# A change to a kernel

A Trainium2 kernel in raw Bass. Each change is traced through the code before it is run; then its result is given, and at the end why.

## The inputs

From the reference program:

~~~python
kernel_name = 'mk_sandwich_d4_jaxref_r8_0198a7'
~~~

The reference program's inputs, by name, type and shape:

~~~text
L0_attn_x: float32 [8, 256, 128]
L0_attn_w_q: float32 [128, 1024]
L0_attn_w_k: float32 [128, 1024]
L0_attn_w_v: float32 [128, 2048]
L0_attn_w_a: float32 [128, 16]
L0_attn_w_b: float32 [128, 16]
L0_attn_w_g: float32 [128, 2048]
L0_attn_w_out: float32 [2048, 128]
L0_attn_A_log: float32 [16]
L0_attn_dt_bias: float32 [16]
L0_attn_conv_q: float32 [1024, 4]
L0_attn_conv_k: float32 [1024, 4]
L0_attn_conv_v: float32 [2048, 4]
L0_attn_norm_w: float32 [128]
L0_ffn_wqkv: float32 [2, 128, 1536]
L0_ffn_q_scale: float32 [2, 64]
L0_ffn_k_scale: float32 [2, 64]
L0_ffn_wo: float32 [2, 512, 128]
L0_ffn_ln_g: float32 [2, 128]
L0_ffn_ln_b: float32 [2, 128]
L0_ffn_w1: float32 [2, 128, 682]
L0_ffn_b1: float32 [2, 682]
L0_ffn_w2: float32 [2, 341, 128]
L0_ffn_b2: float32 [2, 128]
L1_attn_W1_q: float32 [64, 256]
L1_attn_W2_q: float32 [64, 256]
L1_attn_W1_k: float32 [64, 128]
L1_attn_W2_k: float32 [64, 128]
L1_attn_Wv: float32 [128, 128]
L1_attn_bv: float32 [128]
L1_attn_Wo: float32 [128, 128]
L1_attn_bo: float32 [128]
L1_ffn_w1_w: float32 [512, 128]
L1_ffn_w1_s: float32 [512]
L1_ffn_w2_w: float32 [512, 128]
L1_ffn_w2_s: float32 [512]
L1_ffn_h1_w: float32 [512, 512]
L1_ffn_h1_s: float32 [512]
L1_ffn_h2_w: float32 [512, 512]
L1_ffn_h2_s: float32 [512]
L1_ffn_w3_w: float32 [128, 512]
L1_ffn_w3_s: float32 [128]
L2_attn_Wq: float32 [128, 1024]
L2_attn_Wk: float32 [128, 1024]
L2_attn_Wv: float32 [128, 1024]
L2_attn_Wo: float32 [1024, 128]
L2_ffn_gate_W: float32 [128, 8]
L2_ffn_gate_b: float32 [8]
L2_ffn_expert_W: float32 [8, 128, 128]
L2_ffn_expert_b: float32 [8, 128]
L3_attn_ln1_w: float32 [128]
L3_attn_ln1_b: float32 [128]
L3_attn_ln2_w: float32 [128]
L3_attn_ln2_b: float32 [128]
L3_attn_m1_W_in: float32 [512, 128]
L3_attn_m1_conv_w: float32 [256, 4]
L3_attn_m1_conv_b: float32 [256]
L3_attn_m1_W_xp: float32 [136, 256]
L3_attn_m1_W_dt: float32 [256, 8]
L3_attn_m1_dt_b: float32 [256]
L3_attn_m1_A_log: float32 [256, 64]
L3_attn_m1_D: float32 [256]
L3_attn_m1_W_out: float32 [128, 256]
L3_attn_m2_W_in: float32 [512, 128]
L3_attn_m2_conv_w: float32 [256, 4]
L3_attn_m2_conv_b: float32 [256]
L3_attn_m2_W_xp: float32 [136, 256]
L3_attn_m2_W_dt: float32 [256, 8]
L3_attn_m2_dt_b: float32 [256]
L3_attn_m2_A_log: float32 [256, 64]
L3_attn_m2_D: float32 [256]
L3_attn_m2_W_out: float32 [128, 256]
L3_ffn_w_gate: int32 [384, 128]
L3_ffn_w_up: int32 [384, 128]
L3_ffn_w_down: int32 [128, 384]
~~~

## The kernel

This version passes the check below. Parts that the changes do not touch are left out, as marked.

~~~python
from contextlib import ExitStack
import concourse.bass as bass
from concourse import mybir
F32 = mybir.dt.float32
BF16 = mybir.dt.bfloat16
I32 = mybir.dt.int32
ALU = mybir.AluOpType
ACT = mybir.ActivationFunctionType
AXX = mybir.AxisListType.X
P = 128
B, T, D = 8, 256, 128
NT = B * T // P
# ... lines 13 to 15 left out
class Core:
    def __init__(self, nc, dram, ctx):
        self.nc, self.dram, self.parts, self.cleared = nc, dram, 0, []
        sb = lambda name, shape, dt=F32: ctx.enter_context(nc.sbuf_tensor(name, shape, dt))
        self.banks = ctx.enter_context(nc.psum_tensor("banks", [P, 8, 512], F32))
        self.bank = [self.banks[:, i, :] for i in range(8)]
# ... lines 22 to 26 left out
class Part:
# ... lines 28 to 33 left out
    def sb(self, name, shape, dt=F32):
        return self.ctx.enter_context(self.nc.sbuf_tensor(f"{name}_{self.id}", shape, dt))
# ... lines 36 to 48 left out
def across(ap, n):
    return ap.unsqueeze(1).to_broadcast([ap.shape[0], n, *ap.shape[1:]])
# ... lines 51 to 88 left out
def normalise(k, add_y=False, make_ht=True, src=None, affine=None, norm=True, meanwhile=None):
# ... lines 90 to 92 left out
    with Part(k) as p:
# ... lines 94 to 102 left out
        with nc.Block() as block:
# ... lines 104 to 116 left out
            def _(dve):
# ... lines 118 to 127 left out
                if make_ht and norm:
                    layer_norm_steps(nc, dve, src, stats, mv, rstd, var_ready, rstd_ready, r,
                                     lambda t: into_h(src)(t).then_inc(tile_ready, 1))
                    if affine is not None:
                        dve.drain()
                        nc.vector.tensor_tensor(H[:], H[:], across(affine[:, 0, :], NT), ALU.mult)
                        dve.drain()
                        nc.vector.tensor_tensor(H[:], H[:], across(affine[:, 1, :], NT), ALU.add)
# ... lines 136 to 138 left out
            if make_ht:
# ... lines 140 to 150 left out
                def _(act):
                    for g in range(4):
                        act.wait_ge(turned, g + 1)
                        nc.scalar.activation(k.HT[:, 2 * g:2 * g + 2, PAD:PAD + T],
                                             k.bank[g][:].rearrange("p (b t) -> p b t", b=2), ACT.Copy)
                    act.drain()
def ffn_ternary(k, add_y):
# ... lines 158 to 160 left out
    with Part(k) as p:
# ... lines 162 to 180 left out
        with nc.Block() as block:
            @block.tensor
            def _(pe):
                pe.wait_ge(loaded, 48)
                pe.wait_ge(w3_loaded, 32)
                with pe.Fori(0, NCH) as c:
                    x = k.HT[:, bass.ds(c * bpc, bpc), PAD:PAD + T]
# ... lines 188 to 207 left out
            def _(act):
                act.wait_ge(loaded, 48)
                with act.Fori(0, NCH) as c:
# ... lines 211 to 220 left out
            def _(dve):
                dve.sem_inc(out, 1)
                dve.wait_ge(w3_loaded, 32)
                dve.wait_ge(loaded, 48)
                with dve.Fori(0, NCH) as c:
# ... lines 226 to 231 left out
                    nc.vector.tensor_tensor(k.Y[:, bass.ds(c * (CH // P), CH // P), :],
                                            k.bank[0][:].rearrange("p (t d) -> p t d", d=D),
                                            across(s3[:], CH // P), ALU.mult).then_inc(out, 1)
def ffn_int8(k, add_y):
# ... lines 236 to 239 left out
    with Part(k) as p:
# ... lines 241 to 250 left out
        with nc.Block() as block:
            @block.tensor
            def _(pe):
                pe.wait_ge(scaled, 1)
                with pe.Fori(0, NCH) as c:
                    x = k.HT[:, bass.ds(c * bpc, bpc), PAD:PAD + T]
# ... lines 257 to 271 left out
            def _(act):
                with act.Fori(0, NCH) as c:
# ... lines 274 to 277 left out
            def _(dve):
                dve.sem_inc(out, 1)
                dve.wait_ge(loaded, 32)
                nc.vector.tensor_scalar(w[:], wi[:], 1.0 / 127.0, None, ALU.mult).then_inc(scaled, 1)
                with dve.Fori(0, NCH) as c:
# ... lines 283 to 287 left out
                    nc.vector.tensor_copy(k.Y[:, bass.ds(c * (CH // P), CH // P), :],
                                          k.bank[6][:].rearrange("p (t d) -> p t d", d=D)).then_inc(out, 1)
def ffn_experts(k, add_y):
    nc, E, TOPK, EPS, THRES = k.nc, 8, 2, 1e-4, 0.1
    with Part(k) as p:
# ... lines 293 to 296 left out
        S, M, W, V = (p.sb(n, [P, NT, E]) for n in ("score", "mask", "weight", "tmp"))
# ... lines 298 to 309 left out
        with nc.Block() as block:
# ... lines 311 to 314 left out
            def _(pe):
# ... lines 316 to 321 left out
                with pe.Fori(0, B // 2) as bb:
# ... lines 323 to 338 left out
            def _(dve):
                v = nc.vector
                dve.sem_inc(mixed, 4)
                dve.wait_ge(loaded, 80)
                dve.wait_ge(gates, 1)
                v.tensor_tensor(S[:], sc3, across(gb[:], NT), ALU.add)
# ... lines 345 to 359 left out
                for _ in range(TOPK):
# ... lines 361 to 365 left out
                    v.scalar_tensor_tensor(out=V[:], in0=V[:], scalar=-100.0, in1=across(iota[:], NT),
# ... lines 367 to 384 left out
                with dve.Fori(0, B // 2) as bb:
                    v.tensor_copy(xb[:], k.HT[:, bass.ds(bb * 2, 2), PAD:PAD + T]).then_inc(xb_ready, 1)
# ... lines 387 to 408 left out
def flash_attn(k, add_y):
# ... lines 410 to 415 left out
    with Part(k) as p:
# ... lines 417 to 422 left out
        S = p.sb("probs", [P, 2, HG, T])
# ... lines 424 to 438 left out
        def batches(eng, batch):
            with eng.Fori(0, B // 2 - 1) as i:
# ... lines 441 to 451 left out
        with nc.Block() as block:
            @block.tensor
            def _(pe):
# ... lines 455 to 493 left out
                def values(b, slot, u):
# ... lines 495 to 501 left out
                    for h in range(HG):
                        hd = g * HG + h
                        at = h % 2 * 2 + h // 2
                        for kt in range(TPB):
                            i = nc.tensor.matmul(k.bank[6][:, h * DK:(h + 1) * DK], PT[:, s, at * TPB + kt, :],
# ... lines 507 to 546 left out
            def _(act):
                act.sem_inc(pt_ready, 1)
                act.sem_inc(heads_out, 1)
                def read_out(b, slot, n):
                    act.wait_ge(proj, b * 12 + n + 1)
                    nc.scalar.activation(dest(slot, n), k.bank[7], ACT.Copy).then_inc(projected, 1)
                def evacuate(b, u):
                    s = u % 2
                    act.wait_ge(turned, b * NU + u + 3)
                    for h in range(2):
                        i = nc.scalar.activation(PT[:, s, 4 * h:4 * h + 4, :],
                                                 k.bank[4 + h][:].rearrange("p (a q) -> p a q", q=P), ACT.Copy)
                    i.then_inc(pt_ready, 1)
                def out(b, u):
                    g, t = units[u]
                    act.wait_ge(heads, b * NU + u + 1)
                    nc.scalar.activation(O[:, t, g * HG * DK:(g + 1) * HG * DK], k.bank[6][:, 0:HG * DK],
                                         ACT.Copy).then_inc(heads_out, 1)
                def batch(b, slot, behind):
# ... lines 566 to 580 left out
                    for n in range(4):
                        act.wait_ge(o_turned, b * 4 + n + 1)
                        nc.scalar.activation(OT[:, 2 * n:2 * n + 2, :], k.bank[4 + n][:].rearrange("p (c t) -> p c t", t=T),
                                             ACT.Copy).then_inc(ot_ready, 1)
                    act.wait_ge(final, b + 1)
                    nc.scalar.activation(k.Y[:, bass.ds(b * TPB, TPB), :],
                                         k.bank[6][:, 0:TPB * D].rearrange("p (t d) -> p t d", d=D), ACT.Copy).then_inc(done, 1)
# ... lines 588 to 591 left out
            def _(pool):
                pool.sem_inc(weighted, 2)
                with pool.Fori(0, B) as b:
# ... lines 595 to 602 left out
            def _(dve):
                vv = nc.vector
                dve.sem_inc(shifted, 2)
                dve.sem_inc(turned, 2)
                dve.sem_inc(done, 1)
# ... lines 608 to 645 left out
                def load_x(b):
                    vv.tensor_copy(xb[:], k.HT[:, bass.ds(b, 1), PAD:PAD + T].rearrange("p a t -> p (a t)")).then_inc(xb_ready, 1)
# ... lines 648 to 668 left out
def plucker_attn(k, add_y):
# ... lines 670 to 674 left out
    with Part(k) as p:
# ... lines 676 to 685 left out
        E = p.sb("probs", [P, 2, 4, T + P])
# ... lines 687 to 703 left out
        with nc.Block() as block:
            @block.tensor
            def _(pe):
# ... lines 707 to 760 left out
                with pe.Fori(0, B - 1) as b:
# ... lines 762 to 764 left out
            def _(act):
                with act.Fori(0, B) as b:
                    for n in (0, 2):
                        act.wait_ge(turned, b * 4 + n + 1)
                        nc.scalar.activation(qkT[:, n // 2, :, 0:P], k.bank[n].rearrange("p (g t) -> p g t", g=G),
                                             ACT.Copy).then_inc(t_act, 1)
                    for g in range(G):
# ... lines 772 to 775 left out
                        nc.scalar.activation(E[:, s], k.banks[:, 0:4, 0:T + P], ACT.Exp, scale=LC ** -0.5).then_inc(exped, 1)
                    act.wait_ge(o_turned, b + 1)
                    nc.scalar.activation(OT[:], k.bank[7][:, 0:T], ACT.Copy).then_inc(ot_ready, 1)
            @block.gpsimd
            def _(pool):
# ... lines 781 to 785 left out
                with pool.Fori(0, B) as b:
# ... lines 787 to 789 left out
            def _(dve):
# ... lines 791 to 793 left out
                def points(b):
                    vv.tensor_copy(xb[:], k.HT[:, bass.ds(b, 1), PAD - 1:PAD + T].rearrange("p a t -> p (a t)")).then_inc(xb_ready, 1)
# ... lines 796 to 825 left out
                def batch(b, behind):
# ... lines 827 to 833 left out
                    for g, front in enumerate((points, norms, lines, None)):
                        dve.wait_ge(exped, b * G + g + 1)
                        for c in (0, T):
                            at = E[:, g % 2, :, c:c + P]
                            i = vv.tensor_tensor(at, at, across(causal[:], 4), ALU.mult)
# ... lines 839 to 848 left out
                    vv.tensor_tensor(k.Y[:, bass.ds(b * TPB, TPB), :], k.bank[7][:, 256:512].rearrange("p (t d) -> p t d", d=D),
                                     across(bias[:, 1, :], TPB), ALU.add).then_inc(done, 1)
# ... lines 851 to 853 left out
                with dve.Fori(0, B - 1) as b:
# ... lines 855 to 920 left out
def window_attention_layer(k, l, add_y):
    nc, H, DK, HALF = k.nc, 8, 64, 32
    CB, HG, NU, W0, W1 = H * DK // P, 4, 2, P, 192
    with Part(k) as p:
# ... lines 925 to 934 left out
        S = p.sb("scores", [P, 2, HG, W0 + W1])
        E = p.sb("probs", [P, 2, HG, W0 + T])
# ... lines 937 to 961 left out
        with nc.Block() as block:
            @block.tensor
            def _(pe):
# ... lines 965 to 1037 left out
                with pe.Fori(0, B - 1) as b:
# ... lines 1039 to 1041 left out
            def _(act):
                def read_out(b, t):
                    act.wait_ge(q["proj"], b * TPB + t + 1)
                    nc.scalar.activation(raw[:, t], k.banks[:, 4:7, :], ACT.Copy).then_inc(q["read_out"], 1)
                def batch(b, behind):
# ... lines 1047 to 1049 left out
                    nc.scalar.activation(v[:], raw[:, :, 2, :], ACT.Copy).then_inc(q["v_moved"], 1)
                    for n in (0, 2):
                        act.wait_ge(q["turned"], b * 4 + n + 1)
                        nc.scalar.activation(qkT[:, n // 2, :, 0:P], k.bank[n].rearrange("p (c t) -> p c t", c=CB),
                                             ACT.Copy).then_inc(q["t_act"], 1)
# ... lines 1055 to 1068 left out
                    for u in range(NU):
                        for n in (0, 1):
                            act.wait_ge(q["p_turned"], (b * NU + u) * 3 + n + 1)
                            nc.scalar.activation(ET[:, u, 4 * n:4 * n + 4, :], k.bank[TB[u] + n].rearrange("p (a t) -> p a t", t=P),
                                                 ACT.Copy).then_inc(q["pt_act"], 1)
                    act.wait_ge(q["o_turned"], b + 1)
                    for n in range(2):
                        i = nc.scalar.activation(OT[:, 2 * n:2 * n + 2, :], k.bank[n].rearrange("p (c t) -> p c t", t=T), ACT.Copy)
# ... lines 1077 to 1080 left out
                with act.Fori(1, B - 1) as b:
# ... lines 1082 to 1084 left out
            def _(pool):
# ... lines 1086 to 1093 left out
                with pool.Fori(0, B) as b:
# ... lines 1095 to 1098 left out
                    flat = ss[:].rearrange("p t a h -> p (t a h)")
                    g.tensor_tensor(flat, flat, half[:], ALU.pow).then_inc(q["norm_ready"], 1)
                    for t in range(TPB):
                        pool.wait_ge(q["normed"], b * TPB + t + 1)
                        for a in range(2):
                            g.tensor_tensor(qk[:, t, a], qn[:, t, a], across(tab[:, t, a, 0, :], H), ALU.mult).then_inc(q["turned_part"], 1)
            @block.vector
            def _(dve):
                vv = nc.vector
                dve.sem_inc(q["heads_out"], 1)
                dve.sem_inc(q["y_added"], 1)
                dve.wait_ge(q["zeroed"], 1)
                dve.wait_ge(q["loaded"], 80)
                def load_x(b):
                    x = lambda lo, at: k.HT[lo:lo + 64, bass.ds(b, 1), at:at + T].rearrange("p a t -> p (a t)")
# ... lines 1114 to 1131 left out
                def rotated(b):
                    for t in range(TPB):
                        for a in range(2):
                            for lo in (0, HALF):
                                vv.tensor_tensor(qr[:, t, a, :, lo:lo + HALF], qn[:, t, a, :, HALF - lo:DK - lo],
                                                 across(tab[:, t, a, 1, lo:lo + HALF], H), ALU.mult)
# ... lines 1138 to 1164 left out
                def batch(b, behind):
# ... lines 1166 to 1183 left out
                    y = k.Y[:, bass.ds(b * TPB, TPB), :]
# ... lines 1185 to 1191 left out
                with dve.Fori(0, B - 1) as b:
                    batch(b, b + 1)
                batch(B - 1, None)
def window_ffn_layer(k, l):
    nc, KB, CH = k.nc, 3, 512
    NCH, bpc = B * T // CH, CH // T
    with Part(k) as p:
# ... lines 1199 to 1210 left out
        with nc.Block() as block:
            @block.tensor
            def _(pe):
                pe.wait_ge(loaded, 64)
                with pe.Fori(0, NCH) as c:
                    x = k.HT[:, bass.ds(c * bpc, bpc), PAD:PAD + T]
# ... lines 1217 to 1229 left out
            def _(act):
                act.wait_ge(loaded, 64)
                with act.Fori(0, NCH) as c:
# ... lines 1233 to 1236 left out
            def _(dve):
                dve.sem_inc(out, 1)
                dve.wait_ge(loaded, 64)
                nc.vector.tensor_tensor(k.Y[:], k.Y[:], across(b2[:], NT), ALU.add)
                dve.drain()
                with dve.Fori(0, NCH) as c:
# ... lines 1243 to 1247 left out
                    y = k.Y[:, bass.ds(c * (CH // P), CH // P), :]
# ... lines 1249 to 1268 left out
def gated_delta(k, add_y):
# ... lines 1270 to 1275 left out
    with Part(k) as p:
# ... lines 1277 to 1291 left out
        rD, Dm, Ds, A, AT, Pm, PT, Tm, TT = (G2(n) for n in ("g_masked", "decay", "decay_strict", "A", "A_turned",
# ... lines 1293 to 1295 left out
        wdelta, lamq, S = Pm[:, 0], Pm[:, 1], k.H[0:DK, 0:HG, :]
        names = ("xb", "qk", "v", "gate", "rD", "Dps", "Dexp", "Ds", "Dm", "qk_silu", "v_silu", "gate_silu", "ss", "ssr",
                 "qkn", "turned", "qkT", "G", "A0", "A", "P", "APt", "AT", "PTr", "T1", "bv", "gatew",
                 "Yps", "Yp", "Tps", "TTps", "T", "TT", "KS", "R1", "QS", "dps", "delta", "wdelta", "Sps", "S",
                 "Ops", "O", "osq", "osum", "orstd", "y", "yT_ps", "yT", "fin", "done", "through_pe", "through_pool")
        q = {n: p.sem(n) for n in names}
        flat = lambda a: a.rearrange("p h t -> p (h t)")
# ... lines 1303 to 1306 left out
        def pairs(eng, pair):
            def batch(b, before, behind):
                pair(b, 0, before, (b, 1))
                with eng.Fori(1, NG - 1) as hg:
# ... lines 1311 to 1313 left out
            with eng.Fori(1, B - 1) as b:
# ... lines 1315 to 1322 left out
        with nc.Block() as block:
            @block.tensor
            def _(pe):
# ... lines 1326 to 1328 left out
                def project_qk(f, n):
                    u, b, hg, c = f
                    for j in range(4):
                        i = mm(k.bank[4][:, n * 256:(n + 1) * 256], xb[:, c * P + j:c * P + j + P],
                               (wq, wk)[n][:, j, bass.ds(hg * 256, 256)], start=j == 0, stop=j == 3)
                    if n == 1:
                        i.then_inc(q["qk"], 1)
                def project_v(f, taps):
                    u, b, hg, c = f
                    for j in taps:
                        i = mm(k.bank[5], xb[:, c * P + j:c * P + j + P], wv[:, j, bass.ds(hg * 512, 512)],
# ... lines 1340 to 1342 left out
                def project_gate(f):
                    u, b, hg, c = f
                    mm(k.bank[6], xb[:, 3 + c * P:3 + c * P + P], wg[:, bass.ds(hg * 512, 512)],
                       start=True, stop=True).then_inc(q["gate"], 1)
                def decays(f):
                    w("rD", f[0])
                    mm(k.bank[7], tri[:, 0, :], flat(rD[:, f[3]]), start=True, stop=True).then_inc(q["Dps"], 1)
                def turn_qk(f):
# ... lines 1351 to 1353 left out
                    pe.sem_inc(q["through_pe"], 1)
# ... lines 1355 to 1404 left out
                def out(last):
                    u, b, hg, c = last
                    w("yT", u)
                    for h in range(HG):
                        i = mm(k.bank[3][:, 0:D], yT[:, c, h, :], wout[:, bass.ds(hg * HG + h, 1), :].rearrange("p a d -> p (a d)"),
# ... lines 1410 to 1501 left out
            def _(act):
                w = lambda n, u, per=1, j=1: act.wait_ge(q[n], u * per + j)
                def copy(dst, src):
                    return nc.scalar.activation(dst, src, ACT.Copy)
# ... lines 1506 to 1508 left out
                def exp_decays(f):
                    w("Dps", f[0])
                    nc.scalar.activation(flat(Dm[:, f[3]]), k.bank[7], ACT.Exp).then_inc(q["Dexp"], 1)
                def copy_qkT(f):
                    w("turned", f[0])
                    copy(flat(qkT[:, f[3], 0:HG]), k.bank[4][0:DK, :])
                    copy(flat(qkT[:, f[3], HG:]), k.bank[5][0:DK, :]).then_inc(q["qkT"], 1)
                def copy_ap(f):
                    w("APt", f[0])
                    copy(flat(AT[:, f[3]]), k.bank[4]).then_inc(q["AT"], 1)
                    copy(flat(PT[:, f[3]]), k.bank[5]).then_inc(q["PTr"], 1)
                def copy_y(last):
                    u, b, hg, c = last
                    w("yT_ps", u)
                    copy(flat(yT[:, c]), k.bank[3]).then_inc(q["yT"], 1)
                def pair(b, hg, before, behind):
                    for (u, _, _, c), f, last in steps(b, hg, before, behind):
                        for l in range(1, NLEV):
                            if l < LV:
                                w("Tps", u, LV - 1, l)
                                copy(cols(flat(Tm[:, c]), l, 0), packed(1, l)).then_inc(q["T"], 1)
                            w("TTps", u, LV, l)
                            copy(cols(flat(TT[:, c]), l, 1), packed(2, l)).then_inc(q["TT"], 1)
# ... lines 1532 to 1543 left out
                        copy(flat(delta[:, c]), k.bank[0]).then_inc(q["delta"], 1)
# ... lines 1545 to 1547 left out
                        nc.scalar.activation(sq[:, c].rearrange("p h d -> p (h d)"), flat(O[:, c]), ACT.Square).then_inc(q["osq"], 1)
                        if c == 0:
                            w("Sps", b * NG + hg)
                            copy(flat(S), k.bank[3][0:DK, :]).then_inc(q["S"], 1)
# ... lines 1552 to 1561 left out
            def _(pool):
# ... lines 1563 to 1566 left out
                def alone():
                    pool.sem_inc(q["through_pool"], 1)
                def front(f):
                    u, b, hg, c = f
                    col = lambda a: a[:, bass.ds(b * (TPB * H) + hg * HG + c * H, HG)]
                    w("O", u, 1, 1)
                    alone()
                    tt(rD[:, c], across(tri[:, 1, :], HG), over(col(g), P), ALU.mult).then_inc(q["rD"], 1)
                    tt(Ds[:, c], across(tri[:, 1, :], HG), over(col(nbeta), P), ALU.mult)
# ... lines 1576 to 1581 left out
                    tt(Dm[:, c], Dm[:, c], across(tri[:, 2, :], HG), ALU.mult).then_inc(q["Dm"], 1)
# ... lines 1583 to 1586 left out
                    tt(gate[:, c], gate[:, c], across(nw[:], HG), ALU.mult).then_inc(q["gatew"], 1)
                    w("A0", u)
                    tt(A[:, c], A[:, c], across(k.ident[:], HG), ALU.add).then_inc(q["A"], 1)
# ... lines 1590 to 1598 left out
            def _(dve):
# ... lines 1600 to 1605 left out
                vv.tensor_copy(step[:].rearrange("p l c h t -> p (l c h) t"), across(k.ident[:], every))
                dve.drain()
                dve.sem_inc(q["O"], 2)
                def load_x(b):
                    vv.tensor_copy(xb[:], k.HT[:, bass.ds(b, 1), PAD - 3:].rearrange("p a t -> p (a t)")).then_inc(q["xb"], 1)
# ... lines 1611 to 1631 left out
                def level0(f):
                    u, b, hg, c = f
                    w("A", u)
                    tt(Tm[:, c], A[:, c], across(lev0[:, 0, :], HG), ALU.mult)
                    w("AT", u)
                    tt(TT[:, c], AT[:, c], across(lev0[:, 1, :], HG), ALU.mult).then_inc(q["T1"], 1)
# ... lines 1638 to 1646 left out
                def add_y(last):
                    u, b, hg, c = last
                    w("fin", u)
                    y = k.Y[:, bass.ds(b * TPB + c, 1), :].rearrange("p a d -> p (a d)")
                    tt(y, k.bank[3][:, 0:D], y, ALU.add).then_inc(q["done"], 1)
                def pair(b, hg, before, behind):
                    for (u, _, _, c), f, last in steps(b, hg, before, behind):
                        col = lambda a: a[:, bass.ds(b * (TPB * H) + hg * HG + c * H, HG)]
# ... lines 1655 to 1658 left out
                        for l in range(1, NLEV):
                            w("Yps", u, LV, l)
                            tt(cols(flat(step[:, l - 1, c]), l, 0).rearrange("p (h n) s -> p h n s", h=HG),
                               packed(0, l).rearrange("p (h n) s -> p h n s", h=HG),
                               across(lev[:, l - 1, :].rearrange("p (n s) -> p n s", s=1 << l), HG), ALU.mult).then_inc(q["Yp"], 1)
# ... lines 1664 to 1710 left out
def delta_prologue(k, p, m):
    nc, H, TH = k.nc, 16, NT * 16
    wab, al = p.sb("wab", [P, 2 * H]), p.sb("alog_dtbias", [P, 2, H])
    with Part(k) as own:
# ... lines 1715 to 1720 left out
        with nc.Block() as block:
# ... lines 1722 to 1762 left out
            def _(dve):
# ... lines 1764 to 1766 left out
                v.tensor_tensor(z[:], ab[:, :, 0:H], across(al[:, 1, :], NT), ALU.add).then_inc(q["z"], 1)
# ... lines 1768 to 1779 left out
                v.scalar_tensor_tensor(out=g3, in0=z[:], scalar=-1.0, in1=across(al[:, 0, :], NT), op0=ALU.mult,
# ... lines 1781 to 1786 left out
                for n in "qkv":
                    w = m["w" + n]
                    v.tensor_tensor(w[:], w[:], across(wide[n][:], 4), ALU.mult)
                dve.drain()
def lay_out_mamba(i, d, np):
    E, N, R = 2 * D, 64, D // 16
# ... lines 1793 to 1827 left out
def add_norm_to_input(k, p, affine):
# ... lines 1829 to 1832 left out
    with nc.Block() as block:
# ... lines 1834 to 1842 left out
        def _(dve):
# ... lines 1844 to 1847 left out
            nc.vector.tensor_tensor(k.Y[:], k.Y[:], across(affine[:, 0, :], NT), ALU.mult)
            dve.drain()
            nc.vector.tensor_tensor(k.Y[:], k.Y[:], across(affine[:, 1, :], NT), ALU.add)
# ... lines 1851 to 1853 left out
SN, SE = 64, 2
SCH = 512
SNC = B * T // SCH
CPAD = 3
def mamba_memories(p):
    m = {}
    m["xp"] = p.sb("xp_padded", [P, B, CPAD + T])
    m["xc"] = p.sb("xc", [P, SE, B * T])
    m["sz"] = p.sb("silu_z", [P, SE, B * T])
    m["dt"] = p.sb("dt", [P, SE, B * T])
    m["dtx"] = p.sb("dtx", [P, SE, B * T])
    for n in ("hm_b", "hm_c", "lo"):
        m[n] = p.sb("bc_" + n, [P, B * T], BF16)
    m["A"] = p.sb("A", [P, SE, SN])
    m["sel"] = p.sb("selectors", [P, 3, SN], BF16)
    m["self"] = p.sb("selectors_f32", [P, 3, SN])
    m["cw"] = p.sb("conv_and_biases", [P, SE, 7])
    m["wout"] = p.sb("w_out", [P, SE, D])
    return m
def mamba_inputs(k, m, mem):
    nc, R = k.nc, D // 16
    xp, xc, sz, dt, dtx = (mem[n] for n in ("xp", "xc", "sz", "dt", "dtx"))
    cw = mem["cw"]
    with Part(k) as p:
        win, wxp = p.sb("w_in", [P, 4 * P]), p.sb("w_xp", [P, SE, 3 * P + R])
        wdt = p.sb("w_dt", [R, 2 * P])
        dtlo = p.sb("dt_low", [R, B * T])
        en, u = p.sb("exp_minus_abs", [P, SE, B * T]), p.sb("one_plus", [P, SE, B * T])
        hi, mid = p.sb("high", [P, SCH], BF16), p.sb("middle", [P, SCH], BF16)
        r1 = p.sb("rest", [P, SCH])
# ... lines 1884 to 1887 left out
        with nc.Block() as block:
# ... lines 1889 to 1894 left out
            def _(pe):
# ... lines 1896 to 1907 left out
                for c in range(SNC):
                    for n, (lo, w) in enumerate(((0, P), (P, P), (2 * P, P), (3 * P, R))):
                        if c > 1:
                            pe.wait_ge(q["bc_read"], 4 * (c - 2) + n + 1)
                        for e in range(SE):
                            i = nc.tensor.matmul(k.bank[c % 2 * 4 + n][0:w, :], wxp[:, e, lo:lo + w], xc[:, e, c * SCH:(c + 1) * SCH],
                                                 start=e == 0, stop=e == SE - 1)
                        i.then_inc(q["bc"], 1)
                pe.wait_ge(q["dtlo_ready"], SNC)
                for e in range(SE):
                    for c in range(SNC):
                        i = nc.tensor.matmul(k.bank[4 - 4 * e + c], wdt[:, e * P:(e + 1) * P], dtlo[:, c * SCH:(c + 1) * SCH],
# ... lines 1920 to 1922 left out
            def _(act):
                act.wait_ge(q["loaded"], 112)
                for blk in (0, 1):
                    if blk == 1:
                        act.wait_ge(q["conved"], 1)
                    for c in range(SNC):
                        act.wait_ge(q["proj"], blk * 4 + c + 1)
                        nc.scalar.activation(xsrc[:, 2 * c:2 * c + 2, :], k.bank[blk * 4 + c].rearrange("p (b t) -> p b t", b=2),
                                             ACT.Copy).then_inc(q["xp_out"], 1)
                for blk in (0, 1):
                    for c in range(SNC):
                        act.wait_ge(q["proj"], 8 + blk * 4 + c + 1)
                        nc.scalar.activation(sz[:, blk, c * SCH:(c + 1) * SCH], k.bank[blk * 4 + c], ACT.Silu).then_inc(q["z_out"], 1)
                for e in range(SE):
                    act.wait_ge(q["conved"], e + 1)
                    nc.scalar.activation(xc[:, e, :], xc[:, e, :], ACT.Silu, bias=cw[:, e, 4:5]).then_inc(q["xc_ready"], 1)
                nc.scalar.activation(mem["A"][:], mem["A"][:], ACT.Exp).then_inc(q["a_ready"], 1)
                for e in range(SE):
                    act.wait_ge(q["dtp"], e + 1)
                    nc.scalar.activation(en[:, e, :].rearrange("p (c t) -> p c t", t=SCH), k.banks[:, 4 - 4 * e:8 - 4 * e, :],
                                         ACT.Abs, bias=cw[:, e, 5:6])
                act.drain()
                for e in range(SE):
                    nc.scalar.activation(en[:, e, :], en[:, e, :], ACT.Exp, scale=-1.0).then_inc(q["exped"], 1)
                for e in range(SE):
                    act.wait_ge(q["u_ready"], e + 1)
                    nc.scalar.activation(dtx[:, e, :], u[:, e, :], ACT.Ln).then_inc(q["logged"], 1)
            @block.vector
            def _(dve):
                v = nc.vector
                if m == 2:
                    v.tensor_copy(dtx[:, 0, :].rearrange("p (b t) -> p b t", b=B), k.HT[:, :, PAD + T - 1:PAD - 1:-1])
                    dve.drain()
                    v.tensor_copy(k.HT[:, :, PAD:], dtx[:, 0, :].rearrange("p (b t) -> p b t", b=B))
                    dve.drain()
                v.memset(xp[:, :, 0:CPAD], 0.0).then_inc(q["src_ready"], 1)
                dve.wait_ge(q["loaded"], 112)
                v.tensor_copy(mem["sel"][:], mem["self"][:])
                dve.drain()
                for e in range(SE):
                    dve.wait_ge(q["xp_out"], 4 * e + 4)
                    o = xc[:, e, :].rearrange("p (b t) -> p b t", b=B)
                    v.tensor_scalar(o, xp[:, :, 0:T], cw[:, e, 0:1], None, ALU.mult)
                    for j in range(1, 4):
                        dve.drain()
                        i = v.scalar_tensor_tensor(out=o, in0=xp[:, :, j:j + T], scalar=cw[:, e, j:j + 1], in1=o,
                                                   op0=ALU.mult, op1=ALU.add)
                    i.then_inc(q["conved"], 1)
                dve.wait_ge(q["a_ready"], 1)
                v.tensor_scalar(mem["A"][:], mem["A"][:], -1.0, None, ALU.mult)
                for c in range(SNC):
                    cols = slice(c * SCH, (c + 1) * SCH)
                    for n, name in enumerate(("hm_b", "hm_c")):
                        dve.wait_ge(q["bc"], c * 4 + n + 1)
                        bank = k.bank[c % 2 * 4 + n]
                        v.tensor_copy(hi[:], bank)
                        dve.drain()
                        v.tensor_copy(mem[name][0:64, cols], hi[0:64, :])
                        v.tensor_tensor(mem[name][64:128, cols], bank[64:128, :], hi[64:128, :], ALU.subtract)
                        dve.drain()
                        v.engine_nop().then_inc(q["bc_read"], 1)
                    dve.wait_ge(q["bc"], c * 4 + 3)
                    bank = k.bank[c % 2 * 4 + 2]
                    v.tensor_copy(hi[:], bank)
                    dve.drain()
                    v.tensor_tensor(r1[:], bank, hi[:], ALU.subtract).then_inc(q["bc_read"], 1)
                    dve.drain()
                    v.tensor_copy(mid[:], r1[:])
                    dve.drain()
                    v.tensor_tensor(mem["lo"][:, cols], r1[:], mid[:], ALU.subtract)
                    dve.wait_ge(q["bc"], c * 4 + 4)
                    v.tensor_copy(dtlo[:, cols], k.bank[c % 2 * 4 + 3][0:R, :]).then_inc(q["bc_read"], 1)
                    dve.drain()
                    v.engine_nop().then_inc(q["dtlo_ready"], 1)
                for e in range(SE):
                    dve.wait_ge(q["exped"], e + 1)
                    v.tensor_scalar_add(u[:, e, :], en[:, e, :], 1.0).then_inc(q["u_ready"], 1)
                dve.drain()
                for e in range(SE):
                    v.tensor_scalar(dt[:, e, :].rearrange("p (c t) -> p c t", t=SCH), k.banks[:, 4 - 4 * e:8 - 4 * e, :],
                                    cw[:, e, 5:6], 0.0, ALU.add, ALU.max)
                    v.scalar_tensor_tensor(out=en[:, e, :], in0=u[:, e, :], scalar=-1.0, in1=en[:, e, :],
                                           op0=ALU.add, op1=ALU.subtract)
                for e in range(SE):
                    dve.drain()
                    dve.wait_ge(q["logged"], e + 1)
                    v.tensor_tensor(en[:, e, :], dtx[:, e, :], en[:, e, :], ALU.subtract)
                    dve.drain()
                    v.tensor_add(dt[:, e, :], dt[:, e, :], en[:, e, :])
                    dve.drain()
                    v.tensor_tensor(dtx[:, e, :], dt[:, e, :], xc[:, e, :], ALU.mult)
                dve.drain()
                for e in range(SE):
# ... lines 2016 to 2032 stand in the diff
        def onto_all(ap):
            return ap.to_broadcast([P, P])
        with nc.Block() as block:
            @block.tensor
            def _(pe):
                pe.wait_ge(q["zeroed"], 1)
                def row(c, n, part, which, bank, ready):
                    cols = bass.ds(c * SCH, SCH)
                    nc.tensor.matmul(k.bank[bank], onto_all(sel[:, 0, bass.ds(n, 1)]), mem[part][:, cols], start=True, stop=False)
                    nc.tensor.matmul(k.bank[bank], onto_all(sel[:, which, bass.ds(n, 1)]), mem["lo"][:, cols],
                                     start=False, stop=True).then_inc(q[ready], 1)
                def b_row(c, n):
# ... lines 2045 to 2054 stand in the diff
                with pe.Fori(0, SNC) as c:
                    for n in range(LEAD):
                        b_row(c, n)
                    c_row(c, 0)
                    pe.wait_ge(q["y_read"], c + 1)
                    for e in range(SE):
                        nc.tensor.matmul(k.bank[e], zero[:, 0:P], zero[:], start=True, stop=False)
                    with pe.Fori(0, SN // NS - 1) as n4:
                        for s in range(NS):
                            n = n4 * NS + s
                            b_row(c, n + LEAD)
                            c_row(c, n + 1)
                            add_up(c, n, s % 2)
                    for n in range(SN - NS, SN):
                        if n + 1 < SN:
                            c_row(c, n + 1)
                        add_up(c, n, n % 2)
                    for e in range(SE):
                        i = nc.tensor.matmul(k.bank[e], k.ident[:], xc[:, e, bass.ds(c * SCH, SCH)], start=False, stop=True)
                    i.then_inc(q["y_ready"], 1)
            @block.scalar
            def _(act):
                act.wait_ge(q["zeroed"], 1)
                act.wait_ge(q["da_zeroed"], 1)
                nc.scalar.activation(bsb[:, 0, 0:1], bsb[:, 0, 0:1], ACT.Exp)
                act.drain()
                def decay(c, n, s):
                    act.wait_ge(q["scanned"], c * SN + n + 3)
                    act.sem_inc(q["through_act"], 1)
                    for e in range(SE):
                        d3 = dt[:, e, bass.ds(c * SCH, SCH)].rearrange("p (b t) -> p b t", t=T)
                        a3 = k.bank[ABANK + s % 2 * SE + e].rearrange("p (b t) -> p b t", t=T)
                        i = nc.scalar.activation(a3[:, :, 1:], d3[:, :, 1:], ACT.Exp, scale=mem["A"][:, e, bass.ds(n, 1)])
                    i.then_inc(q["da_ready"], 1)
                def copy_b(c, n, s):
# ... lines 2090 to 2122 stand in the diff
                v.memset(k.banks[:, ABANK:ABANK + 2 * SE, :], 0.0).then_inc(q["da_zeroed"], 1)
                def scan(c, n, s):
                    it = c * SN + n
# ... lines 2126 to 2151 stand in the diff
                        i = v.tensor_tensor(z, k.bank[e], z, ALU.mult)
                    i.then_inc(q["y_read"], 1)
def mamba_output(k, m, mem):
    nc = k.nc
    sz, xc = mem["sz"], mem["xc"]
    with Part(k) as p:
        gated_ready, out = p.sem("gated_ready"), p.sem("out")
        with nc.Block() as block:
            @block.tensor
            def _(pe):
                pe.wait_ge(gated_ready, 1)
                for t in range(NT):
                    for e in range(SE):
                        i = nc.tensor.matmul(k.bank[t // 4][:, t % 4 * D:(t % 4 + 1) * D], xc[:, e, t * P:(t + 1) * P],
                                             mem["wout"][:, e, :], start=e == 0, stop=e == SE - 1)
                    if t % 4 == 3:
                        i.then_inc(out, 1)
            @block.vector
            def _(dve):
                v = nc.vector
                for e in range(SE):
                    src = sz[:, e, :].rearrange("p (b t) -> p b t", t=T)
                    if m == 2:
                        src = src[:, :, ::-1]
                    v.tensor_copy(xc[:, e, :].rearrange("p (b t) -> p b t", t=T), src)
                dve.drain()
                v.engine_nop().then_inc(gated_ready, 1)
                for g in range(4):
                    dve.wait_ge(out, g + 1)
                    y, o = k.Y[:, 4 * g:4 * g + 4, :], k.bank[g].rearrange("p (t d) -> p t d", d=D)
                    if m == 1:
                        v.tensor_copy(y, o)
                    else:
                        v.tensor_tensor(y, o, y, ALU.add)
                dve.drain()
def blocks():
    return [gated_delta, window_attn, plucker_attn, ffn_ternary, flash_attn, ffn_experts, bi_mamba, ffn_int8]
def build_program(nc, dram, todo=None):
    with ExitStack() as ctx:
        k = Core(nc, dram, ctx)
        load_residual(k)
        todo = blocks() if todo is None else todo
        for n, block in enumerate(todo):
            block(k, add_y=n > 0)
        normalise(k, add_y=True, make_ht=False)
        store_residual(k)
def tokens_first(a):
    a = a.reshape(-1, P, a.shape[-1])
    return a.transpose(1, 0, 2)
def by_blocks(a):
    return a.reshape(-1, P, a.shape[-1]).transpose(1, 0, 2)
def laid_out(i):
    import numpy as np
    d = {}
    d["x"] = tokens_first(i["L0_attn_x"].reshape(-1, D))
    d["ident"] = np.eye(P, dtype=np.float32)
    d["iota8"] = np.arange(8, dtype=np.float32)
    d["l1f_w12"] = np.stack([i["L1_ffn_w1_w"].T, i["L1_ffn_w2_w"].T], 1)
    d["l1f_sc"] = np.stack([i[f"L1_ffn_{n}_s"].reshape(4, P).T for n in ("w1", "w2", "h1", "h2")], 1)
    d["l1f_wh"] = np.stack([by_blocks(i[f"L1_ffn_{n}_w"].T) for n in ("h1", "h2")], 1)
    d["l1f_w3"] = by_blocks(i["L1_ffn_w3_w"].T)
    d["l1f_s3"] = i["L1_ffn_w3_s"]
    d["l2f_gw"], d["l2f_gb"] = i["L2_ffn_gate_W"], i["L2_ffn_gate_b"]
    d["l2f_ew"] = i["L2_ffn_expert_W"].transpose(1, 0, 2).reshape(D, -1)
    d["l2f_eb"] = i["L2_ffn_expert_b"].reshape(1, -1)
    d["l3f_wgu"] = np.concatenate([i["L3_ffn_w_gate"].T, i["L3_ffn_w_up"].T], 1)
    d["l3f_wd"] = by_blocks(i["L3_ffn_w_down"].T).reshape(P, -1)
    for lay_out in (lay_out_delta, lay_out_window, lay_out_plucker, lay_out_flash, lay_out_mamba):
        lay_out(i, d, np)
    return {n: np.ascontiguousarray(a) for n, a in d.items()}
def kernel(**inputs):
    import numpy as np
    import concourse.bacc as bacc
    from concourse.bass_utils import run_bass_kernel_spmd
    arrays = laid_out({n: np.asarray(a) for n, a in inputs.items()})
    nc = bacc.Bacc("TRN2", target_bir_lowering=False, num_devices=1)
    dram = {n: nc.dram_tensor(f"in_{n}", a.shape, mybir.dt.from_np(a.dtype), kind="ExternalInput").ap()
            for n, a in arrays.items()}
    dram["out"] = nc.dram_tensor("out_0", (P, NT, D), F32, kind="ExternalOutput").ap()
    build_program(nc, dram)
    r = run_bass_kernel_spmd(nc, [{f"in_{n}": a for n, a in arrays.items()}], core_ids=[0])
    return r.results[0]["out_0"].transpose(1, 0, 2).reshape(B, T, D)
~~~

## The check

Each version is built for the chip and then run in the instruction-level simulator with its race detector on. The run must end, and the outputs must be finite and agree with the reference within bounds. A version can fail by a data race, a semaphore race, a deadlock, NaN or inf, wrong values, a read of memory that it has not written, or a refusal by the build. The simulator fills memory that was never written with NaN and refuses most reads of bytes that still belong to an earlier tile. The race detector takes semaphore waits and drains, with what follows from them, as order. Queue order serves between TensorE's matmuls and transposes, except in the row-tile case below; on another engine it does not order a compute instruction's write after an earlier compute instruction's read, whatever the distance. It also counts as data races, when nothing orders them, two engines on one PSUM bank and 32-partition quadrant, reads included; two matmuls from different row tiles of one tiling mode into one bank and quadrant; and two Pool instructions in which different Q7 cores both read or both write the same 16 partitions, the cores being counted from each operand's start partition. A wait on an engine's compute instruction covers its earlier compute instructions. Most reads of SBUF or PSUM bytes last written under another tensor's name are refused, padding included.

## Change 1, to the kernel above

~~~diff
--- before.py
+++ after.py
@@ -2016,17 +2016,18 @@
                     v.tensor_scalar(xc[:, e, :], xc[:, e, :], cw[:, e, 6:7], None, ALU.mult)
                 dve.drain()
 def mamba_scan(k, m, mem):
-    NS = 4
+    NS, DC = 4, 384
     nc = k.nc
     xc, sz, dt, dtx = (mem[n] for n in ("xc", "sz", "dt", "dtx"))
     with Part(k) as p:
         dBx = p.sb("dBx", [P, NS, SE, SCH])
-        h = p.sb("h", [P, 2, SE, SCH])
+        h = p.sb("h", [P, NS, SE, SCH])
         hc = p.sb("hc", [P, 2, SE, SCH])
         bsb = p.sb("b_row", [P, NS, SCH])
+        csb = p.sb("c_row", [P, 2, SCH - DC])
         zero = p.sb("zero", [P, SCH], BF16)
         names = ("zeroed", "da_zeroed", "b_ready", "c_ready", "bsb_ready", "da_ready", "dbx_ready",
-                 "scanned", "through_pool", "through_act", "hc_ready", "hc_free", "y_ready", "y_read")
+                 "scanned", "through_pool", "through_act", "hc_ready", "hcp_ready", "csb_ready", "hc_free", "y_ready", "y_read")
         q = {n: p.sem(n) for n in names}
         sel = mem["sel"]
         CBANK, BBANK, ABANK, LEAD, AHEAD = 2, 3, 4, 4, 2
@@ -2045,10 +2046,12 @@
                     pe.wait_ge(q["bsb_ready"], c * SN + n + 1)
                     row(c, n, "hm_b", 1, BBANK, "b_ready")
                 def c_row(c, n):
-                    pe.wait_ge(q["hc_ready"], c * SN + n + 2)
+                    pe.wait_ge(q["csb_ready"], c * SN + n + 1)
+                    pe.wait_ge(q["hc_ready"], c * SN + n + 3)
                     row(c, n, "hm_c", 2, CBANK, "c_ready")
                 def add_up(c, n, s):
-                    pe.wait_ge(q["hc_ready"], c * SN + n + 3)
+                    pe.wait_ge(q["hcp_ready"], c * SN + n + NS + 1)
+                    pe.wait_ge(q["hc_ready"], c * SN + n + 4)
                     for e in range(SE):
                         i = nc.tensor.matmul(k.bank[e], k.ident[:], hc[:, s, e, :], start=False, stop=False)
                     i.then_inc(q["hc_free"], 1)
@@ -2090,33 +2093,59 @@
                     act.wait_ge(q["b_ready"], c * SN + n + 1)
                     act.wait_ge(q["dbx_ready"], c * SN + n + 1)
                     nc.scalar.activation(bsb[:, s, :], k.bank[BBANK], ACT.Copy).then_inc(q["bsb_ready"], 1)
+                def copy_c(c, n, s):
+                    act.wait_ge(q["c_ready"], c * SN + n + 1)
+                    act.wait_ge(q["hcp_ready"], c * SN + n + NS - 1)
+                    nc.scalar.activation(csb[:, s % 2, :], k.bank[CBANK][:, DC:], ACT.Copy).then_inc(q["csb_ready"], 1)
                 with act.Fori(0, SNC) as c:
+                    for n in range(LEAD):
+                        copy_b(c, n, n)
                     for n in range(AHEAD):
-                        copy_b(c, n, n)
+                        decay(c, n, n)
                     with act.Fori(0, SN // NS - 1) as n4:
                         for s in range(NS):
-                            decay(c, n4 * NS + s, s)
-                            copy_b(c, n4 * NS + s + AHEAD, (s + AHEAD) % NS)
+                            n = n4 * NS + s
+                            decay(c, n + AHEAD, s + AHEAD)
+                            copy_c(c, n, s)
+                            copy_b(c, n + LEAD, s)
                     for n in range(SN - NS, SN):
-                        decay(c, n, n % NS)
                         if n + AHEAD < SN:
-                            copy_b(c, n + AHEAD, (n + AHEAD) % NS)
+                            decay(c, n + AHEAD, n + AHEAD)
+                        copy_c(c, n, n)
             @block.gpsimd
             def _(pool):
                 nc.gpsimd.memset(zero[:], 0.0)
                 nc.gpsimd.memset(bsb[:], 0.0).then_inc(q["zeroed"], 1)
-                for n, slots in (("bsb_ready", 1), ("dbx_ready", NS), ("scanned", NS), ("hc_ready", 2), ("hc_free", 2)):
+                for n, slots in (("bsb_ready", 1), ("dbx_ready", NS), ("scanned", NS), ("hc_ready", 3), ("hc_free", 2),
+                                 ("hcp_ready", NS), ("csb_ready", 1)):
                     pool.sem_inc(q[n], slots)
                 pool.sem_inc(q["y_read"], 1)
+                def times_b(c, n, s):
+                    it = c * SN + n
+                    pool.wait_ge(q["bsb_ready"], it + 2)
+                    pool.wait_ge(q["scanned"], it + 1)
+                    pool.sem_inc(q["through_pool"], 1)
+                    nc.gpsimd.tensor_tensor(dBx[:, s % NS], dtx[:, :, bass.ds(c * SCH, SCH)], across(bsb[:, s % NS, :], SE),
+                                            ALU.mult).then_inc(q["dbx_ready"], 1)
+                def times_c(c, n, s):
+                    it = c * SN + n
+                    pool.wait_ge(q["csb_ready"], it + 2)
+                    pool.wait_ge(q["scanned"], it + NS + 1)
+                    pool.wait_ge(q["hc_free"], it + 1)
+                    pool.sem_inc(q["through_pool"], 1)
+                    nc.gpsimd.tensor_tensor(hc[:, s % 2, :, DC:], h[:, s % NS, :, DC:], across(csb[:, s % 2, :], SE),
+                                            ALU.mult).then_inc(q["hcp_ready"], 1)
                 with pool.Fori(0, SNC) as c:
-                    with pool.Fori(0, SN // NS) as n4:
+                    for n in range(AHEAD):
+                        times_b(c, n, n)
+                    with pool.Fori(0, SN // NS - 1) as n4:
                         for s in range(NS):
-                            it = c * SN + n4 * NS + s
-                            pool.wait_ge(q["bsb_ready"], it + 2)
-                            pool.wait_ge(q["scanned"], it + 1)
-                            pool.sem_inc(q["through_pool"], 1)
-                            nc.gpsimd.tensor_tensor(dBx[:, s], dtx[:, :, bass.ds(c * SCH, SCH)], across(bsb[:, s, :], SE),
-                                                    ALU.mult).then_inc(q["dbx_ready"], 1)
+                            times_b(c, n4 * NS + s + AHEAD, s + AHEAD)
+                            times_c(c, n4 * NS + s, s)
+                    for n in range(SN - NS, SN):
+                        if n + AHEAD < SN:
+                            times_b(c, n + AHEAD, n + AHEAD)
+                        times_c(c, n, n)
             @block.vector
             def _(dve):
                 v = nc.vector
@@ -2126,26 +2155,27 @@
                     dve.wait_ge(q["da_ready"], it + 1)
                     dve.wait_ge(q["dbx_ready"], it + NS + 1)
                     dve.wait_ge(q["hc_ready"], it + 1)
+                    dve.wait_ge(q["hcp_ready"], it + 1)
                     flat = lambda a: a.rearrange("p e t -> p (e t)")
                     at = ABANK + s % 2 * SE
-                    v.tensor_tensor_scan(flat(h[:, s % 2]), flat(k.banks[:, at:at + SE, :]), flat(dBx[:, s]), 0.0, ALU.mult,
+                    v.tensor_tensor_scan(flat(h[:, s % NS]), flat(k.banks[:, at:at + SE, :]), flat(dBx[:, s]), 0.0, ALU.mult,
                                          ALU.add).then_inc(q["scanned"], 1)
                 def times_c(c, n, s):
                     it = c * SN + n
-                    dve.wait_ge(q["c_ready"], it + 1)
+                    dve.wait_ge(q["csb_ready"], it + 2)
                     dve.wait_ge(q["hc_free"], it + 1)
                     dve.wait_ge(q["scanned"], it + NS + 1)
-                    v.tensor_tensor(hc[:, s], h[:, s], across(k.bank[CBANK], SE), ALU.mult).then_inc(q["hc_ready"], 1)
+                    v.tensor_tensor(hc[:, s % 2, :, 0:DC], h[:, s, :, 0:DC], across(k.bank[CBANK][:, 0:DC], SE), ALU.mult).then_inc(q["hc_ready"], 1)
                 with dve.Fori(0, SNC) as c:
                     scan(c, 0, 0)
                     with dve.Fori(0, SN // NS - 1) as n4:
                         for s in range(NS):
                             scan(c, n4 * NS + s + 1, (s + 1) % NS)
-                            times_c(c, n4 * NS + s, s % 2)
+                            times_c(c, n4 * NS + s, s)
                     for n in range(SN - NS, SN):
                         if n + 1 < SN:
                             scan(c, n + 1, (n + 1) % NS)
-                        times_c(c, n, n % 2)
+                        times_c(c, n, n % NS)
                     dve.wait_ge(q["y_ready"], c + 1)
                     for e in range(SE):
                         z = sz[:, e, bass.ds(c * SCH, SCH)]
~~~

### Trace

1. The hunks in order.
- Constants and buffers: `DC = 384`. `h` grows from 2 to `NS` = 4 slots. `csb` [P, 2, 128] is new. Semaphores `hcp_ready` and `csb_ready` are new.
- PE: `c_row` waits on csb_ready and hc_ready. `add_up` waits on hcp_ready and hc_ready.
- ACT: new `copy_c` (bank 2 columns 384:512 into `csb`). `decay` moves to 2 ahead, `copy_b` to 4 ahead.
- Pool: bases change to hc_ready 3, hcp_ready 4, csb_ready 1. `times_b` runs 2 ahead, and the new `times_c` writes `hc[..., DC:]`.
- DVE: `scan` uses 4 h slots and one more wait. `times_c` covers columns 0:384 and waits on csb_ready instead of c_ready.

2. Counter meanings, with it = c*64+n. After event it, the values are:
- bsb it+2, dbx it+5, scanned it+5
- hc_ready it+4, hcp_ready it+5, csb_ready it+2, hc_free it+3
- b_ready, c_ready and da_ready it+1

3. `h` slots: can a scan overwrite a slot still being read? `scan(it)` writes slot it%4, last read by DVE and Pool `times_c(it-4)`.
- `dve.wait_ge(q["hc_ready"], it + 1)` means DVE product it-3 is complete, one stricter than needed.
- `dve.wait_ge(q["hcp_ready"], it + 1)` means Pool product it-4 is complete, exactly enough.
- At it=4 the waits are 5 and 5: DVE product 1 and Pool product 0. At it=255 they are DVE 252 and Pool 251.

The base of 3 for hc_ready looks odd beside 4 slots, but product it-3 is already issued before scan it in DVE order (scan n+1, then product n), so it cannot block itself.

4. The reads of `h`. Both `times_c` functions wait scanned >= it+5, so scan it is complete. Slots match: DVE passes s or n%NS, Pool uses `s % NS`, and the scan uses (s+1)%NS. At n=60..63 the slots are 0..3.

5. `hc`. DVE writes columns 0:384 and Pool 384:512 of slot it%2, so the writes are disjoint and cover 512. Each waits hc_free >= it+1, that is `add_up(it-2)` complete. PE waits hcp >= n+5 and hc_ready >= n+4, so both halves of n are there. Write after write is ordered through the same PE event.

6. Bank 2: can ACT and DVE meet there? PSUM forbids two engines in one bank and quadrant even on disjoint columns (the Trainium skill, PSUM page, on bank collisions). DVE's `dve.wait_ge(q["csb_ready"], it + 2)` requires `copy_c(it)` complete, so ACT has left the bank. `copy_c(it+1)` needs c_ready it+2, which needs `c_row(it+1)`. That waits csb >= it+2 and hc_ready >= it+4, i.e. ACT copy it and DVE product it both complete. The bank is therefore used PE, ACT, DVE in strict turn. The dropped c_ready wait on DVE follows from csb_ready. At a chunk start, `c_row(1,0)` waits 65 and 67: copy 63 and product 63.

7. `csb`. `copy_c(n)` writes slot n%2, last read by Pool product n-2, and waits hcp >= n+3, which is that product. Pool waits csb >= n+2 before reading. ACT writes all 128 columns under this name before any read.

8. The moved work.
- `decay(n)` waits scanned >= n+3, scan n-2 complete. Its bank pair is `s % 2`, where s+2 keeps the parity: decay 4 uses banks 4 and 5, as scan 4 does with `(s+1)%NS`=0. Scan it waits da >= it+1.
- `copy_b(n)` waits dbx >= n+1, product n-4; slots n%4 match, since it passes s for n+4.
- `times_b(n)` waits bsb >= n+2 and scanned >= n+1, scan n-4. All slots match.
- `b_row(n)` still waits for copy n-1 on bank 3.

The first `copy_b` follows the warming Exp on `bsb` only after `act.drain()`.

9. Trip coverage per chunk.
- ACT: copy_b 0..3 then 4..63; decay 0,1, then 2..61, then 62,63; copy_c 0..59 then 60..63.
- Pool: times_b 0,1, then 2..61, 62,63; times_c 0..63.
- DVE: scan and product 0..63.
- PE: b_row 0..63, c_row 0..63, add_up 0..63.

Each total is 64, so the c*64 bases hold in the next chunk.

10. Deadlock by hand. PE issues b_row 0..3 while ACT performs copy_b 0..3 (dbx base 4 covers waits 1..4). Decays 0 and 1 need scanned 3 and 4, the base. Pool makes dBx 0 and 1, and DVE scans 0. For a trip n:
- ACT decay(n+2) needs scan n, issued in DVE's previous trip.
- copy_c(n) needs c_row(n), in PE's previous trip, and Pool product n-2.
- copy_b(n+4) needs b_row(n+4), which follows add_up(n-1) and copy_b(n+3), and Pool times_b(n), two Pool trips earlier.
- Pool times_b(n+2) needs copy_b(n+2), from ACT trip n-2. times_c(n) needs csb n.
- DVE scan(n+1) needs decay(n+1) and times_b(n+1), both from trip n-1.
- PE c_row(n+1) needs copy_c(n) and DVE product n; neither needs anything PE issues later.

Every edge leads to an earlier trip or an earlier step of this trip, so there is no cycle.

11. Chunk change. ACT copy_b(1,0) waits for PE, which reaches it after add_up(63) and the identity matmuls. DVE's y_ready wait needs only PE work already free to run, and PE's y_read wait then closes after its b_rows. Decay(1,1) needs scan 63, before that DVE wait. No cycle arises.

12. Can different increments meet one wait? hc_ready takes 3 from Pool, then DVE's ones. DVE's first comes after csb >= 2, and Pool adds csb's base after hc_ready's. ACT's first csb increment comes after `c_row(0)` saw csb >= 1, which only the base can give. hcp_ready is fed by Pool alone. hc_free's first PE increment follows hcp >= 5, after all bases of that queue. These are ordered.

13. Operand legality. Pool touches `h`, `csb`, `hc`, all SBUF. DVE `times_c` has one PSUM input. Shapes are [P,2,384] and [P,2,128] against `across` of 384 and 128 columns. All Pool operands start at partition 0, so a core keeps its own partitions. Pool's `times_b` and `times_c` share no written bytes.

14. Space. The scan part now holds 16384 + 16384 + 8192 + 8192 + 1024 + 1024 = 51200 bytes. `mamba_inputs`' printed buffers take 2048+3136+1024+8192+16384+16384+1024+1024+2048 = 51264 bytes above the same `mem`, so the new part does not exceed the one already fitting, provided its caller (left out) opens them in turn. `mem` itself is 88856 bytes, well below 208 KiB even with the residual buffers.

15. Weighing. No buffer, bank or counter came out short. The riskiest access is DVE reading bank 2 columns 0:384 beside ACT's new read of the same bank; `dve.wait_ge(q["csb_ready"], it + 2)`, with the hc_ready wait in `c_row`, closes it. Left-out helper lines carry the small remaining doubt. The forecast is a pass.

Verdict before the run: it passes the check (chance of passing: 93 in 100).

### Result

The version passed the check. It also gave the right result on a Trainium2 chip.

## Why change 1 passed

A near version failed with a data race:

~~~text
PsumBankConflict: PSUM bank conflict (core 0): Activation READ(banks) and the earlier DVE READ(banks) both use PSUM bank 2, partitions 0-31, and nothing orders them: the earlier instruction is DVE instruction #4793 and engine Activation is only synchronized with DVE instructions through #4791.
Prior Instruction I-15879 : DVE TensorTensor wait:S[scanned_28]>=R[DVE_tmp_15876] out=[dt.float32@hc_28_set:[[2048, 128], [512, 2], [1, 384]]] in=[dt.float32@h_28_set:[[4096, 128], [512, 2], [1, 384]], dt.float32@banks_set+1024:[[4096, 128], [0, 2], [1, 384]]] op=AluOpType.mult  update:S[hc_ready_28]++1
[cut]
~~~

From that version to this one:

~~~diff
--- before.py
+++ after.py
@@ -2163,5 +2163,5 @@
                 def times_c(c, n, s):
                     it = c * SN + n
-                    dve.wait_ge(q["c_ready"], it + 1)
+                    dve.wait_ge(q["csb_ready"], it + 2)
                     dve.wait_ge(q["hc_free"], it + 1)
                     dve.wait_ge(q["scanned"], it + NS + 1)
~~~

The easiest place to break was PSUM bank 2, which now has two readers: ACT's `copy_c` takes columns `DC:` and DVE's `times_c` takes `0:DC`, on the same partitions. Disjoint columns do not help: the Trainium skill's PSUM page says two engines must not access one bank and 32-partition quadrant at once, reads against reads included, and the message applies the same rule.

`dve.wait_ge(q["csb_ready"], it + 2)` keeps them apart. Pool gives `csb_ready` a base of 1, so it+2 means `copy_c(it)` is complete. Since `copy_c(it)` itself waited for `c_ready`, the row is also there. `c_row(it+1)` then waits `csb_ready` >= it+2 and `hc_ready` >= it+4, so PE overwrites the bank only after both readers finish.

The near version differs in that one line. With `dve.wait_ge(q["c_ready"], it + 1)`, DVE and ACT were both released by the same matmul. Its message names an ACT read and DVE #4793, a TensorTensor writing `hc` from bank 2, with ACT ordered only through #4791. The ACT read is likely the `copy_c` of the same row, since the next `c_row` waits for both readers. #4791 is likely the DVE instruction before the scan that precedes that product, since nothing ACT waits for up to `copy_c(it)` covers scan it+1.

The trace in hindsight. The forecast was right, and step 6 decided it: it quoted the wait that separates the near version from this one and recounted the PE, ACT, DVE turn. Its values hold: `copy_c(it)` leaves `csb_ready` at it+2, and `c_row(1,0)` waits 65 and 67. The sums 51200, 51264 and 88856 bytes also recount correctly. Step 14 rested partly on the caller and residual buffers, which are left out; the accepted build settles that doubt. The simulator run settles steps 10 and 11 on deadlock for the checker, and the separate chip run gave the right result.

To carry over. When a change gives a PSUM bank and 32-partition quadrant a second reading engine, even on disjoint columns, check that one reader is ordered after the other's completion and not merely after the matmul that feeds both, and that the next matmul there is ordered after both.
